# A change to a kernel

A Trainium2 kernel in raw Bass. Each change is traced through the code before it is run; then its result is given, and at the end why.

## The inputs

The reference program's inputs, by name, type and shape:

~~~text
x: float32 [2, 1024, 256]
cond_256: float32 [2, 64]
mask_SxS_bk1: bool [1024, 1024]
L0_cond_rms_w: float32 [256]
L0_cond_wg_W: float32 [256, 8]
L0_cond_wg_b: float32 [8]
L0_cond_gg_W: float32 [64, 8]
L0_cond_gg_b: float32 [8]
L0_cond_W1: float32 [8, 256, 512]
L0_cond_b1: float32 [8, 512]
L0_cond_W2: float32 [8, 512, 512]
L0_cond_b2: float32 [8, 512]
L0_cond_W3: float32 [8, 512, 256]
L0_cond_b3: float32 [8, 256]
L0_attn_Wqkv: float32 [256, 768]
L0_attn_bqkv: float32 [768]
L0_attn_Wg: float32 [256, 682]
L0_attn_bg: float32 [682]
L0_attn_Wu: float32 [256, 682]
L0_attn_bu: float32 [682]
L0_attn_Wd: float32 [682, 256]
L0_attn_bd: float32 [256]
L0_attn_g1: float32 [256]
L0_attn_b1: float32 [256]
L0_attn_g2: float32 [256]
L0_attn_b2: float32 [256]
L0_cond2_Wq: float32 [256, 256]
L0_cond2_Wk: float32 [256, 256]
L0_cond2_Wv: float32 [256, 256]
L0_cond2_Wo: float32 [256, 256]
L0_cond2_rms_scale: float32 [256]
L0_cond2_Wc: float32 [512, 64]
L0_cond2_bc: float32 [512]
L0_ffn_gate_w: float32 [16, 256]
L0_ffn_w_gate: float32 [16, 256, 128]
L0_ffn_w_up: float32 [16, 256, 128]
L0_ffn_w_down: float32 [16, 128, 256]
L0_ffn_sw_gate: float32 [256, 128]
L0_ffn_sw_up: float32 [256, 128]
L0_ffn_sw_down: float32 [128, 256]
~~~

## The kernel

This version passes the check below. Parts that the changes do not touch are left out, as marked.

~~~python
from contextlib import ExitStack
import concourse.bass as bass
from concourse import mybir
ALU = mybir.AluOpType
ACT = mybir.ActivationFunctionType
F32 = mybir.dt.float32
F32R = mybir.dt.float32r
BF16 = mybir.dt.bfloat16
I32 = mybir.dt.int32
U32 = mybir.dt.uint32
U8 = mybir.dt.uint8
AX = mybir.AxisListType
P = 128
GT = 512
ET = 256
PASSES = ((0, 0), (0, 1), (1, 0))
# ... lines 17 to 19 left out
        self.eng, self.sem, self.base, self.k = eng, sem, 0, 0
# ... lines 21 to 27 left out
def adaln_block(nc, d, out):
    T, D = d["x"].shape
    B = d["cond"].shape[0]
    S = T // B
    C = d["cond"].shape[1]
    NT, KC, G = T // P, D // P, T // GT
    TG = GT // P
    NB = NT // B
    E1, _, M1 = d["W1"].shape
    MC = M1 // P
    F = d["Wg"].shape[1]
    FC = -(-F // P)
    FR = F - (FC - 1) * P
    E2, _, H2 = d["w_gate"].shape
# ... lines 42 to 47 left out
    with ExitStack() as ctx:
        def sem(name):
            return ctx.enter_context(nc.semaphore(name))
        def sb(name, shape, dt=F32):
            return ctx.enter_context(nc.sbuf_tensor(name, shape, dt))
        psum = ctx.enter_context(nc.psum_tensor("psum", [P, 8, GT], F32))
        ps = [psum[:, i, :] for i in range(8)]
        ident = sb("ident", [P, P])
        act_hi = sb("act_hi", [P, KC, T], F32R)
        act_lo = sb("act_lo", [P, KC, T], F32R)
        actT = (act_hi, act_lo)
        y = sb("y", [P, NT, D])
        TILES = 2 * T // ET + 2 * (E1 - 2) + 2
        LONG = (TILES + T // ET) * ET
# ... lines 62 to 69 left out
        gate_sems = []
        x_tok = d["x"].rearrange("(i p) d -> p i d", p=P)
        def norm_rows(chain, act_req, act_ack, n_done, var_ap, tmp, eps, scale=1.0):
            chain.link(chain.eng.tensor_scalar(tmp, var_ap, scale, eps, ALU.mult, ALU.add))
            chain.eng.tensor_copy(tmp, tmp).then_inc(act_req, 1)
            chain.eng.wait_ge(act_ack, n_done)
            chain.link(chain.eng.reciprocal(tmp, tmp))
        def stage_gate1():
            def sem(name):
# ... lines 79 to 85 stand in the diff
                "filled", "selected", "ranked", "placed", "scattered"))
            root_in, root, ein, eout = sem("g1_rootin"), sem("g1_root"), sem("g1_ein"), sem("g1_eout")
            with ExitStack() as st:
                def sbl(name, shape, dt=F32):
                    return st.enter_context(nc.sbuf_tensor(name, shape, dt))
# ... lines 91 to 96 stand in the diff
                bia, bib = sbl("g1_ba", [P, E1]), sbl("g1_bb", [P, E1])
                gg = sbl("g1_gg", [C, E1])
                cT, cTb = sbl("g1_cT", [C, B]), sbl("g1_cTb", [C, B, P])
                ss, r = sbl("g1_ss", [P, NT]), sbl("g1_r", [P, NT])
# ... lines 101 to 109 left out
                thr, tri8 = sbl("g1_thr", [P, T // ET]), sbl("g1_tri8", [P, E1, E1])
                cmp_, nt, bt = sbl("g1_cmp", [P, E1, T // ET]), sbl("g1_nt", [P, E1]), sbl("g1_bt", [P, E1])
# ... lines 112 to 114 left out
                block = st.enter_context(nc.Block())
                @block.sync
                def _(sp):
                    for g in range(G):
                        sp.dma_start(xT[:, :, g * GT:(g + 1) * GT],
                                     d["xT"].rearrange("(k p) t -> p k t", p=P)[:, :, g * GT:(g + 1) * GT]).then_inc(loaded[g], 16)
                    sp.dma_start(wg[:, :, :], d["wg_W"].rearrange("(k p) e -> p k e", p=P)).then_inc(w_in, 16)
                    sp.dma_start(rw[:, :], d["rms_w_cols"]).then_inc(w_in, 16)
                    sp.dma_start(bia[:, :], d["wg_b"].partition_broadcast(P)).then_inc(w_in, 16)
                    sp.dma_start(bib[:, :], d["gg_b"].partition_broadcast(P)).then_inc(w_in, 16)
                    sp.dma_start(gg[:, :], d["gg_W"]).then_inc(w_in, 16)
                    sp.dma_start(cT[:, :], d["condT"]).then_inc(w_in, 16)
                    sp.wait_ge(idn, 8)
                    rows = x_rows[0:TILES * ET, :].rearrange("(p n) d -> p n d", p=P)
                    part = TILES * ET // P // 4
                    for n in range(4):
                        sp.dma_start(rows[:, n * part:(n + 1) * part, :],
                                     zero[:, :].unsqueeze(1).to_broadcast([P, part, D])).then_inc(filled, 16)
                @block.gpsimd
                def _(pool):
                    pool.memset(ident[:, :], 0.0).then_inc(idn, 1)
                    pool.wait_ge(idn, 1)
                    pool.affine_select(out=ident[:, :], in_=ident[:, :], compare_op=ALU.not_equal, fill=1.0,
                                       base=0, pattern=[[-1, P]], channel_multiplier=1).then_inc(idn, 1)
                    pool.iota(io[:, :], pattern=[[1, E1]], base=0, channel_multiplier=0,
                              allow_small_or_imprecise_dtypes=True).then_inc(idn, 1)
                    pool.iota(thr[:, :], pattern=[[ET, T // ET]], base=0, channel_multiplier=0,
                              allow_small_or_imprecise_dtypes=True).then_inc(idn, 1)
                    pool.memset(ones[:, :], 1.0).then_inc(idn, 1)
                    pool.memset(tri[:, :], 1.0).then_inc(idn, 1)
                    pool.memset(tri8[:, :, :], 1.0).then_inc(idn, 1)
                    pool.memset(zero[:, :], 0.0).then_inc(idn, 1)
                    pool.wait_ge(idn, 8)
                    pool.affine_select(out=tri[:, :], in_=tri[:, :], compare_op=ALU.is_gt, fill=0.0,
                                       base=0, pattern=[[1, P]], channel_multiplier=-1).then_inc(idn, 1)
                    pool.affine_select(out=tri8[:, :, :], in_=tri8[:, :, :], compare_op=ALU.is_gt, fill=0.0,
                                       base=0, pattern=[[1, E1], [-1, E1]], channel_multiplier=0).then_inc(idn, 1)
# ... lines 152 to 154 left out
                    for i in range(NT):
                        for n in range(2):
                            pool.indirect_dma_start(
                                out=x_rows, out_offset=bass.IndirectOffsetOnAxis(ap=place[:, i, n:n + 1], axis=0),
# ... lines 159 to 161 left out
                def _(act):
                    act.dma_start(xk[:, :, :], x_tok).then_inc(tok_in, 16)
                    act.wait_ge(tok_in, 16)
                    for i in range(NT):
                        if i:
# ... lines 167 to 172 stand in the diff
                    act.activation(w8[:, :, :], z[:, :, :], ACT.Exp).then_inc(eout, 1)
                @block.vector
                def _(dve):
# ... lines 176 to 183 left out
                    for g in range(G):
                        sl = slice(g * GT, (g + 1) * GT)
                        dve.wait_ge(loaded[g], 16)
                        ch.link(dve.tensor_copy(act_hi[:, :, sl], xT[:, :, sl]))
                        dve.tensor_tensor(act_lo[:, :, sl], xT[:, :, sl], act_hi[:, :, sl],
                                          ALU.subtract).then_inc(asplit, 1)
# ... lines 190 to 215 left out
                    dve.wait_ge(idn, 3)
                    dve.wait_ge(idn, 10)
# ... lines 218 to 225 left out
                    ch.link(dve.tensor_tensor(cmp_[:, :, :], cnt[:, :].unsqueeze(2).to_broadcast([P, E1, T // ET]),
                                              thr[:, :].unsqueeze(1).to_broadcast([P, E1, T // ET]), ALU.is_gt))
# ... lines 228 to 245 left out
                def _(pe):
                    pe.wait_ge(wready, 2)
                    for b in range(B):
# ... lines 249 to 260 stand in the diff
                              start=True, stop=False)
                    for k in range(1, NT):
                        pe.matmul(ps[2][:, k * E1:NT * E1], ones[:, :],
                                  sel[:, 0:NT - k, :].rearrange("p i e -> p (i e)"), start=False, stop=k == NT - 1)
                    pe.matmul(ps[2][:, NT * E1:(NT + 1) * E1], ones[:, :], selsum[:, :],
                              start=False, stop=True, skip_group_check=True).then_inc(ranked, 1)
        def stage_experts1():
            win, wsp = [sem(f"e1_win{n}") for n in range(3)], sem("e1_wsplit")
            wch = sem("e1_dve")
            xin, xturned, xhi, xsp = sem("e1_xin"), sem("e1_xturned"), sem("e1_xhi"), sem("e1_xsplit")
            h_ps, evac, h_hi, h_s = sem("e1_hps"), sem("e1_evac"), sem("e1_hhi"), sem("e1_hsplit")
            o_ps, o_add, stored, zeroed = sem("e1_ops"), sem("e1_oadd"), sem("e1_stored"), sem("e1_zeroed")
            unused = sem("e1_unused")
            O2, O3 = KC * M1, KC * M1 + MC * M1
            NW = O3 + MC * D
            PARTS = ((0, O2, KC), (O2, O3, MC), (O3, NW, MC))
            CH = 2 * MC
            CP = CH // 2
            TT = ET // P
            assert TT * D == GT and 2 * ET == GT and KC * ET == GT
            with ExitStack() as st:
                def sbl(name, shape, dt=F32):
                    return st.enter_context(nc.sbuf_tensor(name, shape, dt))
                raw = sbl("e1_raw", [P, NW])
                w = [[sbl(f"e1_w{p}{h}", [P, NW], F32R) for h in "hl"] for p in range(2)]
                h1 = [sbl(f"e1_h1{h}", [P, MC, ET], F32R) for h in "hl"]
                h2 = [sbl(f"e1_h2{h}", [P, MC, ET], F32R) for h in "hl"]
                u = sbl("e1_u", [P, CP, 2, ET])
                xg, xs = sbl("e1_xg", [P, TT, D]), [sbl(f"e1_xs{h}", [P, KC, ET], F32R) for h in "hl"]
                yo, nobody = sbl("e1_yo", [P, TT, D]), sbl("e1_nobody", [P, TT, D])
                rawb, bias = sbl("e1_rawb", [P, 2, MC]), sbl("e1_bias", [P, 2, 2, MC])
                rawb3, bias3 = sbl("e1_rawb3", [P, D]), sbl("e1_bias3", [P, 2, D])
                nc.clear_and_free_semaphores(gate_sems)
                block = st.enter_context(nc.Block())
                def experts(eng, between, step):
                    def turn(t, last):
                        for par in range(2):
                            e = bass.ds(2 * t + par, 1)
                            count = eng.value_load(tiles[0:1, 0, e], min_val=2, max_val=T // ET)
# ... lines 300 to 307 left out
                    count = eng.value_load(tiles[0:1, 0, E1 - 1:E1], min_val=2, max_val=T // ET)
                    first = eng.value_load(tiles[0:1, 1, E1 - 1:E1], min_val=0, max_val=TILES - 3)
                    return first + count
                def load_rows(eng, n):
                    eng.dma_start(tile4(xg), rows(x_rows, n)).then_inc(xin, 16)
                rows = lambda v, n: v.rearrange("(n j p) d -> p n j d", p=P, j=TT)[:, bass.ds(n, 1), :, :]
                tile4 = lambda v: v[:, :, :].unsqueeze(1)
                @block.sync
                def _(sp):
                    def load_weights(e):
                        for n, (name, (o, o_end, c)) in enumerate(zip(("W1", "W2", "W3"), PARTS)):
                            src = d[name].rearrange("e (c p) n -> p e c n", p=P)[:, bass.ds(e, 1), :, :]
                            sp.dma_start(raw[:, o:o_end].rearrange("p (a c n) -> p a c n", a=1, c=c),
                                         src).then_inc(win[n], 16)
                            if n == 0:
                                for m in range(2):
                                    sp.dma_start(rawb[:, m:m + 1, :],
                                                 d[f"b{m + 1}_cols"][:, bass.ds(e, 1), :]).then_inc(win[n], 16)
                            if n == 2:
                                sp.dma_start(rawb3[:, :], d["b3"].rearrange("e d -> (e d)")[bass.ds(e * D, D)]
                                             .partition_broadcast(P)).then_inc(win[n], 16)
                    def store_rows(n):
                        sp.wait_ge(o_add, n + 2)
                        sp.dma_start(rows(y_rows, n), tile4(yo)).then_inc(stored, 16)
                    def step(n, par, par3, _):
                        store_rows(n)
                    def between(t, par, last):
                        if last:
                            return
                        e = 2 * t + par
                        sp.wait_ge(wsp, 3 * (e + 2))
                        load_weights(e + 2)
                    load_weights(0)
                    sp.wait_ge(wsp, 3)
                    load_weights(1)
                    n = experts(sp, between, step)
                    store_rows(n)
                @block.tensor
                def _(pe):
                    def turn_rows(n):
                        pe.wait_ge(xin, (n + 1) * 16)
                        for k in range(KC):
                            for j in range(TT):
                                last = pe.transpose(ps[5][:, k * ET + j * P:k * ET + (j + 1) * P],
                                                    xg[:, j, k * P:(k + 1) * P], ident[:, :])
                        last.then_inc(xturned, 1)
                    def hidden(wt, o, kc, src, n, half):
                        for m in range(MC):
                            c = half * MC + m
# ... lines 357 to 359 left out
                            for k in range(kc):
                                if half and m == 0 and k % 2 == 0:
                                    pe.wait_ge(h_s, (n + 1) * CP + k // 2 + 1)
                                for i, (a, b) in enumerate(PASSES):
                                    last = pe.matmul(bank, wt[a][:, o + k * M1 + m * P:o + k * M1 + (m + 1) * P],
                                                     src[b][:, k, :], start=k + i == 0, stop=k == kc - 1 and i == 2)
                            last.then_inc(h_ps, 1)
                    def layer3(wt, n):
                        pe.wait_ge(h_s, (n + 1) * CP)
                        pe.wait_ge(o_add, n + 1)
                        for j in range(TT):
                            for i, (k, (a, b)) in enumerate((k, p) for k in range(MC) for p in PASSES):
                                last = pe.matmul(ps[4][:, j * D:(j + 1) * D], h2[a][:, k, j * P:(j + 1) * P],
                                                 wt[b][:, O3 + k * D:O3 + (k + 1) * D],
                                                 start=i == 0, stop=i == 3 * MC - 1)
                        last.then_inc(o_ps, 1)
                    def step(n, par, par3, at):
                        if at is not None:
                            pe.wait_ge(wsp, (2 * at[0] + at[1] + 1) * 3)
# ... lines 379 to 382 left out
                        hidden(w[par], O2, MC, h1, n, 1)
# ... lines 384 to 388 left out
                def _(act):
                    act.nop().then_inc(evac, CH)
                    def rows_hi(n):
                        act.wait_ge(xturned, n + 1)
                        act.activation(xs[0][:, :, :], ps[5][:, :].rearrange("p (k t) -> p k t", k=KC),
                                       ACT.Copy).then_inc(xhi, 1)
                    def step(n, par, par3, at):
                        if at is not None:
                            act.wait_ge(wsp, (2 * at[0] + at[1] + 1) * 3)
                        load_rows(act, n + 2)
                        for c in range(CH):
                            if c == MC:
# ... lines 401 to 404 left out
                            act.activation(u[:, c // 2, c % 2, :], ps[c // 2][:, (c % 2) * ET:(c % 2 + 1) * ET],
                                           ACT.Relu, bias=bias[:, par, c // MC, c % MC:c % MC + 1]).then_inc(evac, 1)
# ... lines 407 to 410 left out
                def _(pool):
                    for v in (h2[0][:, :, :], h2[1][:, :, :], w[1][0][:, O3:NW], w[1][1][:, O3:NW]):
                        pool.memset(v.bitcast(F32), 0.0).then_inc(zeroed, 1)
                    pool.memset(bias3[:, 1, :], 0.0).then_inc(zeroed, 1)
# ... lines 415 to 433 left out
                def _(dve):
# ... lines 435 to 437 left out
                    def split_weights(par, e, n):
                        o, o_end, _ = PARTS[n]
                        dve.wait_ge(win[n], (e + 1) * (48, 16, 32)[n])
# ... lines 441 to 445 left out
                        dve.tensor_tensor(w[par][1][:, o:o_end], raw[:, o:o_end], w[par][0][:, o:o_end],
                                          ALU.subtract).then_inc(wsp, 1)
# ... lines 448 to 484 left out
        def weights_split(dve, ch, pairs, done):
            for raw, hi, lo in pairs:
                ch.link(dve.tensor_copy(hi, raw))
                dve.tensor_tensor(lo, raw, hi, ALU.subtract).then_inc(done, 1)
        def norm_root(chain, req, var_ap, tmp, eps, scale=1.0):
            chain.eng.tensor_scalar(tmp, var_ap, scale, eps, ALU.mult, ALU.add).then_inc(req, 1)
        def stage_linear_attention(qp, ff_raw, ff_in):
            gathered = [sem(f"la_in{g}") for g in range(G)]
            w_in, wsp, ones, gin = sem("la_win"), sem("la_wsplit"), sem("la_ones"), sem("la_gin")
# ... lines 494 to 501 left out
            with ExitStack() as st:
                def sbl(name, shape, dt=F32):
                    return st.enter_context(nc.sbuf_tensor(name, shape, dt))
                two = sbl("la_two", [P, NT, 2, D])
                raw = sbl("la_raw", [P, KC, 3 * D])
# ... lines 507 to 551 left out
                def _(sp):
                    sp.dma_start(raw[:, :, :], d["Wqkv"].rearrange("(k p) n -> p k n", p=P)).then_inc(w_in, 16)
                    sp.dma_start(bq[:, :], d["bq_cols"]).then_inc(w_in, 16)
                    sp.dma_start(bkv[:, :], d["bqkv"][D:3 * D].partition_broadcast(P)).then_inc(w_in, 16)
                    for n, name in enumerate(("g1", "be1")):
                        sp.dma_start(gb[:, n, :], d[name].partition_broadcast(P)).then_inc(gin, 16)
# ... lines 558 to 560 left out
                def _(pe):
# ... lines 562 to 617 left out
                    pe.wait_ge(wsp, 1)
# ... lines 619 to 642 left out
                def _(act):
                    def halves(g):
                        act.wait_ge(gathered[g], 16 * 2 * TG)
                        for i in range(g * TG, (g + 1) * TG):
                            act.activation(y[:, i, :], two[:, i, 0, :], ACT.Copy, scale=top2[:, i, 0:1]).then_inc(half, 1)
                    def hi(n):
                        k, sl = split_at(n)
                        act.wait_ge(turned, n0 + n + 1)
                        act.activation(act_hi[:, k, sl], turned_bank(n), ACT.Copy).then_inc(hi_done, 1)
                    def query(n):
# ... lines 653 to 655 left out
                        act.activation(qe_sb[:, n % 2, :], bank_of["q", n], ACT.Exp,
                                       bias=bq[:, n % KC:n % KC + 1])
                        act.activation(qr_sb[:, n % 2, :], bank_of["q", n], ACT.Relu,
                                       bias=bq[:, n % KC:n % KC + 1]).then_inc(qact, 1)
# ... lines 660 to 707 left out
                def _(dve):
# ... lines 709 to 729 left out
                    def bias(i):
# ... lines 731 to 829 left out
        def stage_feed_forward(raw, raw_in):
            d_in, wsp, gin, bin_, padded = (sem(f"ff_{x}") for x in ("din", "wsplit", "gin", "bin", "padded"))
# ... lines 832 to 836 left out
            with ExitStack() as st:
                def sbl(name, shape, dt=F32):
                    return st.enter_context(nc.sbuf_tensor(name, shape, dt))
# ... lines 840 to 851 left out
                def _(sp):
                    sp.wait_ge(padded, 3)
                    for v, s_ in ((bg, "bg"), (bu, "bu")):
                        sp.dma_start(v[:, 0:FC - 1], d[s_ + "_cols"]).then_inc(bin_, 16)
# ... lines 856 to 860 left out
                    for n, name in enumerate(("g2", "be2", "bd")):
                        sp.dma_start(gb[:, n, :], d[name].partition_broadcast(P)).then_inc(gin, 16)
# ... lines 863 to 865 left out
                def _(pe):
                    def up(s):
                        g, m = s // FC, s % FC
                        for v, (wt, bank) in enumerate(((wg, ps[s % 2]), (wu, ps[2 + s % 2]))):
                            if s == 0:
                                pe.wait_ge(wsp, v + 1)
# ... lines 872 to 878 left out
                    def down(g):
                        if g == 0:
                            pe.wait_ge(wsp, 3)
# ... lines 882 to 910 left out
                def _(act):
                    def hi(g):
                        sl = slice(g * GT, (g + 1) * GT)
                        for k in range(KC):
                            act.wait_ge(turned, n0 + g * KC + k + 1)
                            act.activation(act_hi[:, k, sl], ps[6 + k % 2], ACT.Copy).then_inc(hi_done, 1)
# ... lines 917 to 921 left out
                    for s in range(NS):
# ... lines 923 to 926 left out
                        act.activation(sl_sb[:, s % 2, :], ps[s % 2], ACT.Silu,
                                       bias=bg[:, m:m + 1]).then_inc(sil, 1)
# ... lines 929 to 1020 left out
        def stage_project(kT, v_tok, n_live, live_at, mbias, pen, identb):
            w_in, wsp = sem("pj_win"), sem("pj_wsplit")
            qps, qhi, qlo, vps, vev = (sem(f"pj_{x}") for x in ("qps", "qhi", "qlo", "vps", "vev"))
            m_in, cnt_in, cnt_ps, mready, cset = (sem(f"pj_{x}") for x in ("min", "cntin", "cntps", "mready", "cset"))
            with ExitStack() as st:
                def sbl(name, shape, dt=F32):
                    return st.enter_context(nc.sbuf_tensor(name, shape, dt))
                raw = sbl("pj_raw", [P, 3, KC, D])
# ... lines 1029 to 1038 left out
                def _(sp):
                    for n, name in enumerate(("WqT", "WkT", "WvT")):
                        sp.dma_start(raw[:, n, :, :], d[name].rearrange("(k p) n -> p k n", p=P)).then_inc(w_in, 16)
# ... lines 1042 to 1048 left out
                def _(pe):
                    u = 0
                    for n in range(2):
                        pe.wait_ge(wsp, n + 1)
# ... lines 1053 to 1062 left out
                    pe.wait_ge(wsp, 3)
# ... lines 1064 to 1074 left out
                def _(act):
                    for u in range(2 * KC * G):
# ... lines 1077 to 1079 left out
                        act.activation(dst[:, m, g * GT:(g + 1) * GT], ps[u % 4][:, :], ACT.Copy).then_inc(qhi, 1)
                    for i in range(NT):
                        act.wait_ge(vps, i + 1)
                        act.activation(v_tok[:, i, :], ps[4 + i % 3][:, 0:D], ACT.Copy).then_inc(vev, 1)
# ... lines 1084 to 1120 left out
        def stage_attention(kT, v_tok, n_live, live_at, mbias, pen, identb, load_ahead):
# ... lines 1122 to 1125 left out
            with ExitStack() as st:
                def sbl(name, shape, dt=F32):
                    return st.enter_context(nc.sbuf_tensor(name, shape, dt))
# ... lines 1129 to 1210 left out
                def _(act):
# ... lines 1212 to 1218 left out
                    with act.Fori(0, n) as j:
                        exponentials(j, 0)
                        for s in range(NS):
# ... lines 1222 to 1224 left out
                            act.activation(pT[:, s % 2, :, :], ptb, ACT.Copy).then_inc(ptev, 1)
                @block.gpsimd
                def _(pool):
# ... lines 1228 to 1261 left out
                    with pool.Fori(0, n) as j:
# ... lines 1263 to 1266 left out
                        pool.tensor_copy(vb[:, :, :, 0:HD], v_tok[:, :, :].rearrange("p (b q) (h e) -> p b q h e", b=B, e=HD)
                                         [:, :, bass.ds(jt, 1), :, :].rearrange("p b q h e -> p (b q) h e")).then_inc(vb_set, 1)
# ... lines 1269 to 1277 left out
                def _(dve):
# ... lines 1279 to 1291 left out
                    with dve.Fori(0, n) as j:
                        jt = nc.vector.value_load(live_at[0:1, bass.ds(j, 1)], min_val=0, max_val=QT - 1)
# ... lines 1294 to 1296 left out
                        dve.tensor_copy(mb[:, :, :], mbias[:, :, bass.ds(jt * P, P)]).then_inc(mb_set, 1)
# ... lines 1298 to 1326 left out
                        dve.tensor_tensor(v_tok[:, i, :].rearrange("p (h e) -> p h e", e=HD),
                                          acc[:, i // QT, i % QT, :, 0:HD],
                                          rc[:, i, :].unsqueeze(2).to_broadcast([P, NH, HD]), ALU.mult)
# ... lines 1330 to 1338 stand in the diff
                def sbl(name, shape, dt=F32):
                    return st.enter_context(nc.sbuf_tensor(name, shape, dt))
                w = [sbl(f"cd_w{h}", [P, KC, D], F32R) for h in "hl"]
# ... lines 1342 to 1347 stand in the diff
                top, sm = sbl("cd_top", [P, NT, 8]), sbl("cd_sm", [P, NT])
                block = st.enter_context(nc.Block())
                tiles_of = lambda g: range(g * TG, (g + 1) * TG)
                @block.tensor
                def _(pe):
                    def turn(g, first_bank, done, free, n):
                        for k in range(KC):
                            if g:
                                pe.wait_ge(free, n + (g - 1) * KC + k + 1)
                            for j in range(TG):
                                last = pe.transpose(ps[first_bank + k % 2][:, j * P:(j + 1) * P],
                                                    xc[:, g * TG + j, k * P:(k + 1) * P], ident[:, :])
                            last.then_inc(done, 1)
                    def product(g):
                        pe.wait_ge(lo_done, n0 + (g + 1) * KC)
                        for i in tiles_of(g):
                            if i >= 2:
                                pe.wait_ge(copied, i - 1)
                            for n, (k, (a, b)) in enumerate((k, p) for k in range(KC) for p in PASSES):
                                last = pe.matmul(ps[2 + i % 2][:, 0:D], actT[a][:, k, i * P:(i + 1) * P],
                                                 w[b][:, k, :], start=n == 0, stop=n == 3 * KC - 1)
# ... lines 1369 to 1378 stand in the diff
                        turn(g, 4, rturned, rlo, 0)
                    turn(0, 0, turned, lo_done, n0)
                    pe.wait_ge(csb, 1)
                    for b in range(B):
                        pe.matmul(ps[6 + b], cb[:, b, :], wc[:, :], start=True, stop=True).then_inc(modp, 1)
                    pe.wait_ge(wsp, 1)
                    for g in range(G + 1):
# ... lines 1386 to 1389 left out
                        if g == 0:
                            pe.wait_ge(gnormed, 1)
                            pe.wait_ge(normed, 1)
                            for k in range(KC):
                                last = pe.transpose(ps[6][:, k * E2:(k + 1) * E2], gw[:, k * P:(k + 1) * P],
                                                    ident[0:E2, 0:E2])
                            last.then_inc(gps, 1)
# ... lines 1397 to 1403 stand in the diff
                        sl = slice(g * GT, (g + 1) * GT)
                        for k in range(KC):
                            act.wait_ge(wait, n + g * KC + k + 1)
                            act.activation(act_hi[:, k, sl], ps[banks + k % 2], ACT.Copy).then_inc(done, 1)
# ... lines 1408 to 1416 left out
                    act.activation(gj[:, :], gw[:, :], ACT.Square, accum_out=gn[:, :]).then_inc(gsq, 1)
                    hi(0, 0, turned, hi_done, n0)
                    act.wait_ge(gsq, 1)
                    act.activation(gn[:, :], gn[:, :], ACT.Sqrt).then_inc(groot, 1)
                    for g in range(G + 1):
# ... lines 1422 to 1425 left out
                            act.wait_ge(rreq, g + 1)
                            sl = slice(g * TG, (g + 1) * TG)
                            act.activation(r[:, sl], r[:, sl], ACT.Sqrt).then_inc(root, 1)
# ... lines 1429 to 1434 stand in the diff
                    act.activation(z[:, :, :], z[:, :, :], ACT.Exp, scale=-1.0).then_inc(zout, 1)
                @block.vector
                def _(dve):
                    ch = dve_chain.on(dve)
                    bc3 = lambda v: v.unsqueeze(2).to_broadcast([P, NT, E2])
                    def lo(g, banks, wait, done, n):
                        sl = slice(g * GT, (g + 1) * GT)
# ... lines 1442 to 1457 left out
                    weights_split(dve, ch, [(raw[:, :, :], w[0][:, :, :], w[1][:, :, :])], wsp)
# ... lines 1459 to 1464 left out
                    dve.wait_ge(groot, 1)
                    ch.link(dve.tensor_scalar(gn[:, :], gn[:, :], 1e-12, None, ALU.max))
                    ch.link(dve.reciprocal(gn[:, :], gn[:, :]))
                    dve.tensor_scalar(gw[:, :], gw[:, :], gn[:, 0:1], None, ALU.mult).then_inc(gnormed, 1)
                    for g in range(G + 1):
# ... lines 1470 to 1482 left out
                        if g:
                            lo(g - 1, 4, rhi, rlo, 0)
                        if g < G:
                            norm(g)
                        if g == 0:
                            dve.wait_ge(gps, 1)
                            gsrc = ps[6][:, 0:KC * E2].rearrange("p (k e) -> p k e", k=KC)
                            ch.link(dve.tensor_copy(gT[0][:, :, :], gsrc))
                            dve.tensor_tensor(gT[1][:, :, :], gsrc, gT[0][:, :, :], ALU.subtract).then_inc(gsp, 1)
                    dve.wait_ge(root2, 1)
# ... lines 1493 to 1499 stand in the diff
                    ch.link(dve.reciprocal(sc[:, :, :], z[:, :, :]))
                    for i in range(NT):
                        last = dve.max(top[:, i, :], sc[:, i, :])
# ... lines 1503 to 1511 left out
                    dve.memset(comb[:, :, E2:E2 + 1], 1.0)
                    ch.link(dve.tensor_tensor(comb[:, :, 0:E2], sc[:, :, :], bc3(sm[:, :]), ALU.mult))
        OU, OD, NW2 = KC * H2, 2 * KC * H2, 2 * KC * H2 + D
        def load_expert2(sp, raw, win, e, slot):
            for name, o, c, n in (("w_gate", 0, KC, H2), ("w_up", OU, KC, H2), ("w_down", OD, 1, D)):
                src = d[name].rearrange("e (c p) n -> p e c n", p=P)[:, bass.ds(e, 1), :, :]
                sp.dma_start(raw[:, slot, o:o + c * n].rearrange("p (a c n) -> p a c n", a=1, c=c),
                             src).then_inc(win[slot], 16)
        def stage_experts2(comb, raw, w, win, wsp):
# ... lines 1521 to 1523 left out
            NE = E2 + 1
            SP_ = 2 * G
            HS = 4
            with ExitStack() as st:
                def sbl(name, shape, dt=F32):
                    return st.enter_context(nc.sbuf_tensor(name, shape, dt))
                sl_sb, h32 = sbl("e2_silusb", [P, 2, GT]), sbl("e2_h32sb", [P, 2, GT])
                hh = [sbl(f"e2_h{h}", [P, HS, GT], F32R) for h in "hl"]
                block = st.enter_context(nc.Block())
                @block.sync
                def _(sp):
                    with sp.Fori(1, E2 // 2) as t:
                        for slot in range(2):
                            sp.wait_ge(wsp, 2 * t - 1 + slot)
                            load_expert2(sp, raw, win, 2 * t + slot, slot)
                    sp.wait_ge(wsp, E2 - 1)
                    for name, o, c, n in (("sw_gate", 0, KC, H2), ("sw_up", OU, KC, H2), ("sw_down", OD, 1, D)):
                        sp.dma_start(raw[:, 0, o:o + c * n].rearrange("p (c n) -> p c n", c=c),
                                     d[name].rearrange("(c p) n -> p c n", p=P)).then_inc(win[0], 16)
                    o_tok = out.rearrange("(i p) d -> p i d", p=P)
                    for g in range(G):
                        sp.wait_ge(used, (E2 * G + g + 1) * TG + 4)
# ... lines 1546 to 1548 left out
                def _(pe):
                    def up(s, step, e):
                        par, g = (s // G) % 2, s % G
                        if g == 0:
                            pe.wait_ge(wsp, e + 1)
                        for v, (o, bank) in enumerate(((0, ps[s % 2]), (OU, ps[2 + s % 2]))):
                            pe.wait_ge((sil, h32d)[v], step + 1)
                            for n, (k, (a, b)) in enumerate((k, p) for k in range(KC) for p in PASSES):
                                last = pe.matmul(bank[:, :], w[par][a][:, o + k * H2:o + (k + 1) * H2],
                                                 actT[b][:, k, g * GT:(g + 1) * GT], start=n == 0,
# ... lines 1559 to 1579 left out
                def hidden_steps(eng, body):
                    for s in range(LAG):
                        body(s, s, None, 0, False)
                    with eng.Fori(0, E2 // 2 - 1) as t:
                        for s in range(SP_):
                            body(s + LAG, t * SP_ + s + LAG, s, t, False)
                    for s in range(SP_):
                        body(s + LAG, (E2 // 2 - 1) * SP_ + s + LAG, s, E2 // 2 - 1, True)
                    for s in range(G):
                        body(s + LAG if s + LAG < G else None, E2 * G + s + LAG, s, E2 // 2, True)
# ... lines 1590 to 1609 left out
                def _(dve):
                    dve.nop().then_inc(h32d, 2)
                    dve.nop().then_inc(used, 4)
                    def split(par, loads, ch):
                        dve.wait_ge(win[par], 48 * loads)
                        ch.link(dve.tensor_copy(w[par][0][:, :], raw[:, par, :]))
                        dve.tensor_tensor(w[par][1][:, :], raw[:, par, :], w[par][0][:, :], ALU.subtract).then_inc(wsp, 1)
                    chains = [Chain(dve, dch), Chain(dve, sem("e2_dve2"))]
                    def body(s, step, out_s, t, last_turn):
# ... lines 1619 to 1627 left out
                        if out_s is not None:
                            g = out_s % G
                            first = (step - LAG) * TG
                            for j in range(TG):
# ... lines 1632 to 1634 left out
                                dve.scalar_tensor_tensor(out=y[:, i, :], in0=ps[4 + j][:, 0:D],
                                                         scalar=comb[:, i, bass.ds(2 * t + out_s // G, 1)],
                                                         in1=y[:, i, :], op0=ALU.mult, op1=ALU.add).then_inc(used, 1)
                            if g == G - 1 and s is not None:
                                par = out_s // G
                                if not (last_turn and par):
                                    chains[par].base, chains[par].k = t, 0
                                    split(par, t + 2, chains[par])
                    hidden_steps(dve, body)
        stage_gate1()
        stage_experts1()
        qp = [sb(f"qp{h}", [P, KC, T], F32R) for h in "hl"]
        with ExitStack() as st:
            ff_raw = [st.enter_context(nc.sbuf_tensor(f"ff_raw{n}", [P, KC, F], F32)) for n in range(2)]
            ff_in = [sem(f"ff_in{n}") for n in range(2)]
            stage_linear_attention(qp, ff_raw, ff_in)
            stage_feed_forward(ff_raw, ff_in)
        v_tok = sb("v_tok", [P, NT, D])
        pre = (sb("cd_raw", [P, KC, D]), sb("cd_wc", [C, 2 * D]), sb("cd_cT", [C, B]), sb("cd_bc", [P, 2 * D]),
               sb("cd_rs", [P, D]), sb("cd_gw", [E2, D]))
        e2_raw = sb("e2_raw", [P, 2, NW2])
        pre_in, e2_in, e2_split = sem("cd_loaded"), [sem(f"e2_in{n}") for n in range(2)], sem("e2_split")
        def load_ahead(sp):
            raw, wc, cT, bc, rs, gw = pre
            sp.dma_start(cT[:, :], d["condT"]).then_inc(pre_in, 16)
            sp.dma_start(gw[:, :], d["gate_w"]).then_inc(pre_in, 16)
            sp.dma_start(raw[:, :, :], d["WoT"].rearrange("(k p) n -> p k n", p=P)).then_inc(pre_in, 16)
            sp.dma_start(wc[:, :], d["WcT"]).then_inc(pre_in, 16)
            sp.dma_start(bc[:, :], d["bc"].partition_broadcast(P)).then_inc(pre_in, 16)
            sp.dma_start(rs[:, :], d["rms_scale"].partition_broadcast(P)).then_inc(pre_in, 16)
            for slot in range(2):
                load_expert2(sp, e2_raw, e2_in, slot, slot)
        with ExitStack() as st:
            def sbm(name, shape, dt=F32):
                return st.enter_context(nc.sbuf_tensor(name, shape, dt))
            kT = [sbm(f"kT{h}", [P, KC, T], F32R) for h in "hl"]
# ... lines 1671 to 1675 left out
        comb = sb("comb", [P, NT, E2 + 1])
# ... lines 1677 to 1679 left out
def kernel(**inputs):
# ... lines 1681 to 1686 left out
    arrays = {
        "x": x.reshape(-1, x.shape[-1]), "xT": x.reshape(-1, x.shape[-1]).T,
        "cond": a["cond_256"], "condT": a["cond_256"].T, "mask": a["mask_SxS_bk1"].view(np.int32),
# ... lines 1690 to 1694 left out
        "WqT": a["L0_cond2_Wq"].T, "WkT": a["L0_cond2_Wk"].T, "WvT": a["L0_cond2_Wv"].T,
        "WoT": a["L0_cond2_Wo"].T, "rms_scale": a["L0_cond2_rms_scale"], "WcT": a["L0_cond2_Wc"].T,
# ... lines 1697 to 1700 left out
    for n in ("1", "2", "3"):
        arrays["W" + n], arrays["b" + n] = a["L0_cond_W" + n], a["L0_cond_b" + n]
        if n != "3":
            b = arrays["b" + n]
            arrays[f"b{n}_cols"] = b.reshape(b.shape[0], -1, P).transpose(2, 0, 1)
    def cols(v):
        return v[:v.size // P * P].reshape(-1, P).T
    arrays["rms_w_cols"], arrays["bq_cols"] = cols(arrays["rms_w"]), cols(arrays["bqkv"][:x.shape[-1]])
# ... lines 1709 to 1717 left out
~~~

## The check

Each version is built for the chip and then run in the instruction-level simulator with its race detector on. The run must end, and the outputs must be finite and agree with the reference within bounds. A version can fail by a data race, a semaphore race, a deadlock, NaN or inf, wrong values, a read of memory that it has not written, or a refusal by the build. The simulator fills memory that was never written with NaN and refuses most reads of bytes that still belong to an earlier tile.

## Change 1, to the kernel above

~~~diff
--- before.py
+++ after.py
@@ -79,7 +79,7 @@
                 gate_sems.append(nc.alloc_semaphore(name=name))
                 return gate_sems[-1]
             loaded, tok_in, w_in = [sem(f"g1_xT{g}") for g in range(G)], sem("g1_x"), sem("g1_w")
-            idn = sem("g1_ident")
+            idn, flat, flat_out = sem("g1_ident"), sem("g1_flat"), sem("g1_flatout")
             wready, asplit = sem("g1_wready"), sem("g1_split")
             sq, logit, cbias = sem("g1_sq"), sem("g1_logit"), sem("g1_cbias")
             filled, selected, ranked, placed, scattered = (sem(f"g1_{x}") for x in (
@@ -91,6 +91,7 @@
                 xT = sbl("g1_xTraw", [P, KC, T])
                 xk = sbl("g1_xtok", [P, NT, D])
                 junk = sbl("g1_junk", [P, D])
+                lgT = sbl("g1_lgT", [E1, T])
                 wg = sbl("g1_wg", [P, KC, E1])
                 rw = sbl("g1_rw", [P, KC])
                 wgh, wgl = sbl("g1_wgh", [P, KC, E1], F32R), sbl("g1_wgl", [P, KC, E1], F32R)
@@ -167,6 +168,9 @@
                             act.wait_ge(sq, i)
                         act.activation(junk[:, :], xk[:, i, :], ACT.Square,
                                        accum_out=ss[:, i:i + 1]).then_inc(sq, 1)
+                    for g in range(G):
+                        act.wait_ge(flat, g + 1)
+                        act.activation(lgT[:, g * GT:(g + 1) * GT], ps[3 + g][0:E1, :], ACT.Copy).then_inc(flat_out, 1)
                     act.wait_ge(root_in, 1)
                     act.activation(r[:, :], r[:, :], ACT.Sqrt).then_inc(root, 1)
                     act.wait_ge(ein, 1)
@@ -249,12 +253,17 @@
                         last = pe.matmul(ps[1][:, b * E1:(b + 1) * E1], cTb[:, b, :], gg[:, :], start=True, stop=True)
                     last.then_inc(cbias, 1)
                     w2 = (wgh, wgl)
+                    for g in range(G):
+                        pe.wait_ge(asplit, g + 1)
+                        for n, (k, (a, b)) in enumerate((k, p) for k in range(KC) for p in PASSES):
+                            last = pe.matmul(ps[3 + g][0:E1, :], w2[a][:, k, :], actT[b][:, k, g * GT:(g + 1) * GT],
+                                             start=n == 0, stop=n == 3 * KC - 1)
+                        last.then_inc(flat, 1)
                     for i in range(NT):
                         if i % TG == 0:
-                            pe.wait_ge(asplit, i // TG + 1)
-                        for n, (k, (a, b)) in enumerate((k, p) for k in range(KC) for p in PASSES):
-                            last = pe.matmul(ps[0][:, i * E1:(i + 1) * E1], actT[a][:, k, i * P:(i + 1) * P],
-                                             w2[b][:, k, :], start=n == 0, stop=n == 3 * KC - 1)
+                            pe.wait_ge(flat_out, i // TG + 1)
+                        last = pe.transpose(ps[0][:, i * E1:(i + 1) * E1], lgT[:, i * P:(i + 1) * P],
+                                            ident[0:E1, 0:E1])
                     last.then_inc(logit, 1)
                     pe.wait_ge(selected, 1)
                     pe.matmul(ps[2][:, 0:NT * E1], tri[:, :], sel[:, :, :].rearrange("p i e -> p (i e)"),
@@ -1330,9 +1339,9 @@
         def stage_condition(xc, comb, pre, loaded, e2_raw, e2_w, e2_in, e2_split):
             raw, wc, cT, bc, rs, gw = pre
             names = ("sil", "csb", "mod", "wsp", "ops", "copied", "sq", "rreq", "root", "normed", "sq2",
-                     "rturned", "rhi", "rlo", "gsq", "groot", "gnormed", "gps", "gsp", "lps", "zin", "zout", "root2")
+                     "rturned", "rhi", "rlo", "gsq", "groot", "gnormed", "gps", "gsp", "lps", "zin", "zout", "root2", "flat", "flatout")
             (sil, csb, modp, wsp, ops, copied, sq, rreq, root, normed, sq2,
-             rturned, rhi, rlo, gsq, groot, gnormed, gps, gsp, lps, zin, zout, root2) = (sem(f"cd_{x}") for x in names)
+             rturned, rhi, rlo, gsq, groot, gnormed, gps, gsp, lps, zin, zout, root2, flat, flat_out) = (sem(f"cd_{x}") for x in names)
             n0 = turns_done[0]
             turns_done[0] += KC * G
             with ExitStack() as st:
@@ -1342,6 +1351,7 @@
                 cb, mod = sbl("cd_cb", [C, B, P]), sbl("cd_mod", [P, B, 2 * D])
                 ss, r, ss2 = sbl("cd_ss", [P, NT]), sbl("cd_r", [P, NT]), sbl("cd_ss2", [P, NT])
                 junk = sbl("cd_junk", [P, 2, 2, D])
+                lgT = sbl("cd_lgT", [E2, T])
                 gj, gn = sbl("cd_gj", [E2, D]), sbl("cd_gn", [E2, 1])
                 gT = [sbl(f"cd_gT{h}", [P, KC, E2], F32R) for h in "hl"]
                 z, sc, rep = sbl("cd_z", [P, NT, E2]), sbl("cd_sc", [P, NT, E2]), sbl("cd_rep", [P, NT, E2])
@@ -1369,10 +1379,17 @@
                             last.then_inc(ops, 1)
                     def logits(g):
                         pe.wait_ge(rlo, (g + 1) * KC)
+                        if g:
+                            pe.wait_ge(flat_out, g)
+                        for n, (k, (a, b)) in enumerate((k, p) for k in range(KC) for p in PASSES):
+                            last = pe.matmul(ps[7][0:E2, :], gT[a][:, k, :], actT[b][:, k, g * GT:(g + 1) * GT],
+                                             start=n == 0, stop=n == 3 * KC - 1)
+                        last.then_inc(flat, 1)
+                    def turn_logits(g):
+                        pe.wait_ge(flat_out, g + 1)
                         for i in tiles_of(g):
-                            for n, (k, (a, b)) in enumerate((k, p) for k in range(KC) for p in PASSES):
-                                last = pe.matmul(ps[7][:, i * E2:(i + 1) * E2], actT[a][:, k, i * P:(i + 1) * P],
-                                                 gT[b][:, k, :], start=n == 0, stop=n == 3 * KC - 1)
+                            last = pe.transpose(ps[6][:, i * E2:(i + 1) * E2], lgT[:, i * P:(i + 1) * P],
+                                                ident[0:E2, 0:E2])
                         last.then_inc(lps, 1)
                     def turn_result(g):
                         pe.wait_ge(normed, g + 1)
@@ -1397,7 +1414,10 @@
                             pe.wait_ge(gsp, 1)
                         else:
                             turn_result(g - 1)
+                            if g >= 2:
+                                turn_logits(g - 2)
                             logits(g - 1)
+                    turn_logits(G - 1)
                 @block.scalar
                 def _(act):
                     def hi(g, banks, wait, done, n):
@@ -1429,6 +1449,8 @@
                         if g:
                             hi(g - 1, 4, rturned, rhi, 0)
                             squares(g - 1, normed, 0, ss2, sq2)
+                            act.wait_ge(flat, g)
+                            act.activation(lgT[:, (g - 1) * GT:g * GT], ps[7][0:E2, :], ACT.Copy).then_inc(flat_out, 1)
                     act.wait_ge(sq2, NT)
                     act.activation(ss2[:, :], ss2[:, :], ACT.Sqrt).then_inc(root2, 1)
                     act.wait_ge(zin, 1)
@@ -1493,7 +1515,7 @@
                     ch.link(dve.tensor_scalar(ss2[:, :], ss2[:, :], 1e-12, None, ALU.max))
                     ch.link(dve.reciprocal(ss2[:, :], ss2[:, :]))
                     dve.wait_ge(lps, G)
-                    dve.tensor_tensor(z[:, :, :], ps[7][:, 0:NT * E2].rearrange("p (i e) -> p i e", i=NT),
+                    dve.tensor_tensor(z[:, :, :], ps[6][:, 0:NT * E2].rearrange("p (i e) -> p i e", i=NT),
                                       bc3(ss2[:, :]), ALU.mult).then_inc(zin, 1)
                     dve.wait_ge(zout, 1)
                     ch.link(dve.tensor_scalar(z[:, :, :], z[:, :, :], 1.0, None, ALU.add))
~~~

### Trace

1. The hunks, in order.
 - Gate 1 semaphores: `flat` and `flat_out` are added beside `idn`, appended to `gate_sems`.
 - Gate 1 buffers: `lgT`, [E1, T] fp32 in SBUF.
 - Gate 1 ScalarE: after the squares, G copies from `ps[3 + g][0:E1, :]` to `lgT`, each waiting on `flat` and incrementing `flat_out`.
 - Gate 1 TensorE: logits are now computed transposed into banks 3+g, then `pe.transpose` writes `ps[0]` from `lgT` with `ident[0:E1, 0:E1]`.
 - Condition semaphores: the same two names, in both the tuple and `names`.
 - Condition buffers: `lgT`, [E2, T].
 - Condition TensorE: `logits(g)` goes to `ps[7][0:E2, :]`; the new `turn_logits(g)` goes to `ps[6]`, followed by `lps`.
 - Condition loop: `turn_logits(g - 2)` for g >= 2, and `turn_logits(G - 1)` after the loop.
 - Condition ScalarE: one copy of `ps[7]` to `lgT` per group.
 - Condition VectorE: z is read from `ps[6]` instead of `ps[7]`.

2. Semaphores in gate 1. `flat` is incremented only by the last matmul of each group: values 1..G. ScalarE waits for g+1. `flat_out` is incremented by ScalarE copies in order and TensorE waits for `i // TG + 1`: with i=0 it is 1, with i=TG it is 2, with the last i it is G. Each has one incrementing engine, so no wait can be met by a different source. The tuple unpacking matches: `sem("g1_ident"), sem("g1_flat"), sem("g1_flatout")`, three for three.

3. Arithmetic of the new gate 1 product. A matmul gives `lhsT.T @ rhs`. With `w2[a][:, k, :]` [128, E1] stationary and `actT[b]` [128, 512] moving, the output is [E1, 512], one full 2 KiB fp32 bank. PASSES is ((0,0),(0,1),(1,0)); swapping which operand takes a and which takes b gives the same three products: hi·hi, hi·lo, lo·hi. The group starts at n=0 and stops at 3·KC−1. The transpose of `lgT[:, i*P:(i+1)*P]`, [E1, 128], gives [128, E1] at column i·E1, as the old layout had. Values are right if every operand is ready.

4. Banks in gate 1. The printed TensorE code uses banks 0, 1 and 2, and the new writes use 3..3+G−1. ScalarE reads bank 3+g only after `flat` g+1, while TensorE has moved on to bank 4+g. The Trainium skill makes two engines on one bank × quadrant an error; here they are in different banks, and the semaphore is attached to the last matmul, which completes in program order. No conflict is visible.

5. Who writes `ident` before its new reader? In gate 1 the writers are GpSimd: `pool.memset(ident[:, :], 0.0).then_inc(idn, 1)`, then `pool.affine_select(out=ident[:, :], ...).then_inc(idn, 1)`. So `ident` is final only at `idn` >= 2. The old TensorE code read `ones` and `tri` of GpSimd's tiles, and did so only after `pe.wait_ge(selected, 1)`, which lies behind VectorE's `dve.wait_ge(idn, 10)`. It did not read `ident` in this stage.

6. Can an existing wait carry `idn` to the new transposes? Each of TensorE's waits before the first transpose is examined.
 - `pe.wait_ge(wready, 2)`: set by VectorE, in part of its code that is not printed.
 - `pe.wait_ge(asplit, g + 1)`: VectorE, after `dve.wait_ge(loaded[g], 16)`. The `loaded` DMAs are issued by the sync queue before its `sp.wait_ge(idn, 8)`, so they bring nothing from GpSimd.
 - `pe.wait_ge(flat_out, i // TG + 1)`: ScalarE, whose preceding waits are `tok_in` (its own DMA), `sq` (its own) and `flat` (TensorE). None involves `idn`.
 The weight DMAs behind `w_in` are also issued before `sp.wait_ge(idn, 8)`.

7. The one place left is VectorE before the split loop (lines 176 to 183), which is not printed. The printed VectorE waits on `idn` are `dve.wait_ge(idn, 3)` and `dve.wait_ge(idn, 10)`, and both stand after the loop that increments `asplit`. They therefore come too late to order anything TensorE learns from `asplit`. Weight scaling, splitting and the condition broadcast, which `wready` names, consume `wg`, `rw` and `cT`; none of those is written by GpSimd. The printed lines give no edge from the two `ident` writes to `pe.transpose(... ident[0:E1, 0:E1])`. In time GpSimd would finish long before, but engines are ordered only through semaphores, so this is an unordered write and read of the same SBUF bytes.

8. Deadlock in gate 1. ScalarE now waits for `flat` before `root_in`. If VectorE waited for `root` before the split loop, a cycle would exist. The loop precedes lines 190 to 215, and where the norm stands is not printed; a root wait ahead of the loop cannot be shown. No cycle is established.

9. Condition stage, banks. `ps[6]` first holds the modulation product, then `gw` transposes read by VectorE as `gsrc`; TensorE waits `gsp` 1 in iteration 0, and the first `turn_logits(0)` runs at g=2 or after the loop. The reader of `ps[6]` for z waits `lps` = G. `ps[7]` is rewritten at g only after `pe.wait_ge(flat_out, g)`, when the copy of group g−1 has completed. These close.

10. Condition loop count. With G=4: g=1 runs logits(0); g=2 turn_logits(0), logits(1); g=3 turn_logits(1), logits(2); g=4 turn_logits(2), logits(3); then turn_logits(3). All four groups are turned and `lps` reaches 4. ScalarE at iteration g waits `flat` g, which TensorE gives after `rlo`, whose VectorE `lo(g - 1, ...)` needs only the earlier `hi`. `ident` here was finished in an earlier block.

11. Operands and space. Transposes are fp32 in and out with an fp32 identity; ScalarE reads PSUM and writes SBUF at partition 0. `lgT` costs 4·T bytes per partition; the full total cannot be formed from the printed lines.

12. Weighing: the missing edge from GpSimd's `ident` to TensorE's new transposes in gate 1 is schedule-independent for a detector of unordered accesses and is met early. In the code as it stands the pair could be ordered only by a wait in the unprinted VectorE lines that carries `idn`, directly or through another engine, which the later `dve.wait_ge(idn, 3)` makes unlikely. The forecast is a data race on `ident`.

Verdict before the run: it fails with a data race (chance of passing: 12 in 100).

### Result

The version failed with a data race.

~~~text
RaceCondition: Single-core race (core 0)
READ(ident) without proper synchronization with prior op WRITE(ident) which is Pool instruction #7, but this READ is only synchronized with Pool instructions through #4.
Prior Instruction I-71 :  PL TensorScalarAffineSelect out=[dt.float32@ident_set:[[128, 128], [1, 128]]] in=[R[Pool_val_1065353216_72], dt.float32@ident_set:[[128, 128], [1, 128]]] base=0 pattern=[[-1, 128]] channel_multiplier=1 compare_op=AluOpType.not_equal fill_value=nan  update:S[g1_ident]++1
Current Instruction I-399 :  PE Matmult wait:S[g1_flatout]>=1 out=[dt.float32@psum_set:[[4096, 128], [1, 8]]] in=[dt.float32@ident_set:[[128, 8], [1, 8]], dt.float32@g1_lgT_set:[[2048, 8], [1, 128]]] start_tensor_calc=True stop_tensor_calc=True is_transpose=True tile_size=(32, 128) tile_position=(0, 0) 
~~~

## Trying a fix

Step 7 found it: I-71 (Pool #7) is the `affine_select` whose increment brings `idn` to 2, and I-399 is the first new `pe.transpose`, waiting only on `g1_flatout` >= 1. TensorE's knowledge of Pool ends at #4, so it needs its own `idn` wait.

~~~diff
--- before.py
+++ after.py
@@ -263,4 +263,6 @@
                         if i % TG == 0:
                             pe.wait_ge(flat_out, i // TG + 1)
+                        if i == 0:
+                            pe.wait_ge(idn, 2)
                         last = pe.transpose(ps[0][:, i * E1:(i + 1) * E1], lgT[:, i * P:(i + 1) * P],
                                             ident[0:E1, 0:E1])
~~~

At `idn` >= 2 both writes of `ident` are complete, and all later transposes follow in TensorE's order. The later increments of `idn` come from GpSimd after the two counted ones, so they do not race with the wait. GpSimd needs nothing from TensorE before them, so no cycle arises. The condition stage reads `ident` from an earlier block. Left-out lines there, around banks 6 and 7 and the new ScalarE wait, are the main remaining risk. Chance of passing: 85 in 100.

The patched version passed the check.

The run confirms that `pe.wait_ge(idn, 2)` before the first transpose cures the race, and that no second fault lay behind it in this check; the patched version was not run on a chip. It adds no more order than `ident` needs and gives up no part of the change. The forecast's risk around banks 6 and 7 and the new ScalarE wait did not come true.

## Why change 1 failed

The rule is that a cross-engine dependency needs a semaphore wait. Before the change TensorE's gate 1 code did not use `ident`; its first printed reader on TensorE, `turn_rows`, stands in a later block, so these lines had no read of `ident` to order.

On a chip the engines are just as unordered, so a late Pool would give TensorE an unfinished identity. That it would be late there is not run.

The trace in hindsight. The forecast was right. Steps 5 to 7 decided it: they list who writes `ident`, go through each of TensorE's waits, and find no edge from `idn`.

Step 4 is wrong for the last group only: after `flat` reaches G, TensorE goes on to the transposes into bank 0, not to bank 4+g; the banks still differ, so its conclusion stands. Step 6 places `wready` in VectorE code that is not printed, and step 7 left lines 176 to 183 open; the result settles that neither orders the write before the read. The claim in step 7 that GpSimd "would finish long before" is a guess, not run. Step 8 left a cycle through `root` open and step 11 the space total; the patched version was built and ran to its end, so neither is a fault. The message confirms E1 = 8 and T = 2048, hence the G = 4 of step 10.

To carry over. When an engine begins to read a shared constant in an earlier stage than before, walk each of its waits, and the waits of the engines behind them, back to the constant's writer; a wait on another tile orders the constant's write only if the increment that it counts is itself ordered after that write, because the engine behind it made the write earlier and the increment is on a compute instruction or on or behind a drain, or because that engine had waited for the write, directly or through other engines.
